# A change to a kernel

A Trainium2 kernel in raw Bass. Each change is traced through the code before it is run; then its result is given, and at the end why.

## The inputs

From the reference program:

~~~python
kernel_name = 'mk_adj_resnorm_d2_adj_r2_b2a982'
~~~

The reference program's inputs, by name, type and shape:

~~~text
x: float32 [64, 128, 384]
adj: bool [64, 128, 128]
L0_gnn_Wq: float32 [384, 384]
L0_gnn_bq: float32 [384]
L0_gnn_Wk: float32 [384, 384]
L0_gnn_bk: float32 [384]
L0_gnn_Wv: float32 [384, 384]
L0_gnn_bv: float32 [384]
L0_gnn_Wf: float32 [384, 384]
L0_gnn_bf: float32 [384]
L1_gnn_W: float32 [12, 384, 32]
L1_gnn_b: float32 [32]
L1_gnn_w_src: float32 [12, 32, 1]
L1_gnn_w_dst: float32 [12, 32, 1]
L1_gnn_H_w: float32 [384, 384]
L1_gnn_H_b: float32 [384]
~~~

## The kernel

This version passes the check below. Parts that the changes do not touch are left out, as marked.

~~~python
import math
from contextlib import ExitStack
import concourse.bass as bass
from concourse import mybir
F32 = mybir.dt.float32
F32R = mybir.dt.float32r
BF16 = mybir.dt.bfloat16
F16 = mybir.dt.float16
U8 = mybir.dt.uint8
ALU = mybir.AluOpType
ACT = mybir.ActivationFunctionType
AX = mybir.AxisListType
GRAPHS, N, D = 64, 128, 384
PAIRS = GRAPHS // 2
C = D // 128
H0 = 6
E0 = D // H0
H1 = 12
E1 = D // H1
# ... lines 20 to 25 stand in the diff
DONE_BY_DMA = 16
SMALL = 5
class Signal:
    def __init__(self, sem, stage, unit, back=0):
        self.sem, self.stage, self.unit, self.back = sem, stage, unit, back
class Turn:
# ... lines 32 to 37 left out
    def count(self, step, turns):
        turns -= self.behind
        if not self.loop:
            self.counts.add((turns, step.unit, step.back))
            return max(min(self.t + turns, PAIRS) * step.unit - step.back, 0)
        return self.registers[turns, step.unit, step.back]
    def now(self, step):
        return self.count(step, 1 - step.stage)
    def prev(self, step):
        return self.count(step, -step.stage)
# ... lines 48 to 52 left out
    def late(self, stage, function, *which):
        if self.runs(stage, 1):
            self.behind = 1
            function(*which)
            self.behind = 0
    def starts(self, stage):
        return not self.loop and self.pair(stage) == 0
# ... lines 60 to 87 left out
        step = readers[users[i]]
# ... lines 89 to 92 left out
def two_layer_graph_attention(nc, x, x_t, adj, weights, biases, row_biases, out):
    with ExitStack() as ctx:
        def sb(name, shape, dt=F32):
            return ctx.enter_context(nc.sbuf_tensor(name, shape, dt))
        def signal(name, stage, unit=2):
            return Signal(ctx.enter_context(nc.semaphore(name)), stage, unit)
        def pair_of(name, stage):
            sem = ctx.enter_context(nc.semaphore(name))
            return [Signal(sem, stage, 2, 1 - g) for g in range(2)]
        w_hi = {n: sb(f"{n}_hi", [128, C, D], F32R) for n in WEIGHTS}
        w_lo = {n: sb(f"{n}_lo", [128, C, D], F32R) for n in WEIGHTS}
        column = {n: sb(f"{n}_col", [128, C]) for n in ("bq", "bk", "bv")}
        rows = {n: sb(f"{n}_rows", [128, size]) for n, size in
                (("b1", E1), ("w_sd", 2 * D))}
        ident = sb("ident", [128, 128])
        ident_bf = sb("ident_bf", [128, 128], BF16)
# ... lines 109 to 114 stand in the diff
        xt_hi = sb("xt_hi", [128, C, 2 * N], F32R)
        xt_lo = sb("xt_lo", [128, C, 2 * N], F32R)
        x_raw = sb("x_raw", [128, 2, D])
        adj0 = sb("adj0", [128, 2, N], U8)
# ... lines 119 to 121 left out
        q_hi = sb("q_hi", [128, C, 2 * N], F32R)
        q_lo = sb("q_lo", [128, C, 2 * N], F32R)
        k_hi = sb("k_hi", [128, C, 2 * N], F32R)
        k_lo = sb("k_lo", [128, C, 2 * N], F32R)
# ... lines 126 to 129 left out
        p0t_hi = sb("p0t_hi", [128, 2, H0 * N], F16)
        p0t_lo = sb("p0t_lo", [128, 2, H0 * N], F16)
        ctx_rcp = sb("ctx_rcp", [128, 2, H0])
        ctx_n = sb("ctx_n", [128, 2, D])
        ctx_hi = sb("ctx_hi", [128, 2, C, N], F32R)
        ctx_lo = sb("ctx_lo", [128, 2, C, N], F32R)
# ... lines 136 to 138 left out
        rstd = sb("rstd", [128, 2, 1])
        shift0 = sb("shift0", [128, 2, 1])
        x1 = sb("x1", [128, 2, D])
        x1_kept = sb("x1_kept", [128, 2, D])
# ... lines 143 to 149 stand in the diff
        sd_res = sb("sd_res", [128, 2, 2, H1])
        sd_parts = sb("sd_parts", [128, 2, 2, 64], BF16)
        sd_t = sb("sd_t", [128, 2, N], BF16)
        dst_row = sb("dst_row", [128, 2, H1, N], BF16)
        z = sb("z", [128, 2, H1 * N])
        z_max = sb("z_max", [128, 2, H1])
        p1_hi = sb("p1_hi", [128, 2, DMA_HEADS * N], F16)
        p1_lo = sb("p1_lo", [128, 2, DMA_HEADS * N], F16)
        p1t_hi = sb("p1t_hi", [128, 2, H1 * N], F16)
        p1t_lo = sb("p1t_lo", [128, 2, H1 * N], F16)
        f_rcp = sb("f_rcp", [128, 2, H1])
# ... lines 161 to 174 left out
        zp = ctx.enter_context(nc.psum_tensor("zp", [128, 3, 512], F32))
        fp = ctx.enter_context(nc.psum_tensor("fp", [128, 512], F32))
        w_loaded = {n: signal(f"{n}_loaded", 0, 1) for n in WEIGHTS}
        w_hi_ready = {n: signal(f"{n}_hi_ready", 0, 1) for n in WEIGHTS}
        w_lo_ready = {n: signal(f"{n}_lo_ready", 0, 1) for n in WEIGHTS}
        small_loaded = signal("small_loaded", 0, 1)
# ... lines 181 to 186 stand in the diff
        ones_ready = signal("ones_ready", 0, 1)
        heads_ready = signal("heads_ready", 0, 1)
        flat_ready = signal("flat_ready", 0, 1)
        consts_ready = signal("consts_ready", 0, 1)
        fills_ready = signal("fills_ready", 0, 1)
        passed = ctx.enter_context(nc.semaphore("passed"))
        xt_loaded = signal("xt_loaded", -1, DONE_BY_DMA)
        x_loaded = signal("x_loaded", -1, DONE_BY_DMA)
        adj0_loaded = signal("adj0_loaded", -1, DONE_BY_DMA)
        xt_split = signal("xt_split", -1)
        xt_hi_made = signal("xt_hi_made", -1)
        adj1_loaded = signal("adj1_loaded", 0, DONE_BY_DMA)
        mask0_ready = signal("mask0_ready", 0)
        qk_mm = [signal(f"qk_mm{j}", 0) for j in range(C)]
        qk_hi = [signal(f"qk_hi{j}", 0) for j in range(C)]
        qk_lo = [signal(f"qk_lo{j}", 0) for j in range(C)]
        sc_mm, sc_masked = pair_of("sc_mm", 0), pair_of("sc_masked", 0)
        sc_min, sc_exp = pair_of("sc_min", 0), pair_of("sc_exp", 0)
        v_mm, v_r = pair_of("v_mm", 0), pair_of("v_r", 0)
        v_done = [pair_of(f"v_done{i}", 0) for i in range(3)]
        pt_mm = [pair_of(f"pt_mm{k}", 0) for k in range(2)]
        pt_hi = [pair_of(f"pt_hi{k}", 0) for k in range(2)]
        pt_lo = [pair_of(f"pt_lo{k}", 0) for k in range(2)]
        ctx_mm, ctx_inv, ctx_ready = pair_of("ctx_mm", 0), pair_of("ctx_inv", 0), pair_of("ctx_ready", 0)
        ct_mm, ct_hi, ct_lo = pair_of("ct_mm", 0), pair_of("ct_hi", 0), pair_of("ct_lo", 0)
        pr_mm, y_ready, y_stats = pair_of("pr_mm", 0), pair_of("y_ready", 0), pair_of("y_stats", 0)
        y_mom, y_var, y_rstd = pair_of("y_mom", 0), pair_of("y_var", 0), pair_of("y_rstd", 0)
        x1_ready = pair_of("x1_ready", 0)
# ... lines 215 to 223 stand in the diff
        sdt_mm, sd_copied = signal("sdt_mm", 1), signal("sd_copied", 1)
        dst_flat = [signal(f"dst_flat{g}", 1, DONE_BY_DMA) for g in range(2)]
        z_mm, z_maxed = pair_of("z_mm", 1), pair_of("z_maxed", 1)
        z_copied, z_leaky = pair_of("z_copied", 1), pair_of("z_leaky", 1)
        z_sub, z_exp = pair_of("z_sub", 1), pair_of("z_exp", 1)
        w1_hi, w1_lo = pair_of("w1_hi", 1), pair_of("w1_lo", 1)
        wt_turned = [signal(f"wt_turned{g}", 1, 2 * DONE_BY_DMA) for g in range(2)]
        wt_mm, wt_hi, wt_lo = pair_of("wt_mm", 2), pair_of("wt_hi", 2), pair_of("wt_lo", 2)
        f_mm, f_inv, f_norm = pair_of("f_mm", 2), pair_of("f_inv", 2), pair_of("f_norm", 2)
        f_min, f_exp = pair_of("f_min", 2), pair_of("f_exp", 2)
        f_elu, f_diff, f_gated = pair_of("f_elu", 2), pair_of("f_diff", 2), pair_of("f_gated", 2)
        y2_ready, y2_stats, y2_mom = pair_of("y2_ready", 2), pair_of("y2_stats", 2), pair_of("y2_mom", 2)
        y2_var, y2_rstd, out_ready = pair_of("y2_var", 2), pair_of("y2_rstd", 2), pair_of("out_ready", 2)
        stored = [signal(f"stored{g}", 2, DONE_BY_DMA) for g in range(2)]
        norm0_shift, norm1_shift = pair_of("norm0_shift", 0), pair_of("norm1_shift", 2)
        readers = {"sdt": sd_copied}
        for j in range(C):
            readers[f"qk{j}"] = qk_lo[j]
        for g in range(2):
            readers.update({f"v{g}": v_r[g], f"h{g}": h_raw[g], f"g{g}": g_tanh[g], f"pr{g}": y_ready[g],
                            f"sc{g}": sc_masked[g], f"z{g}": z_leaky[g], f"ctx{g}": ctx_ready[g],
                            f"f{g}": f_norm[g], f"x1t{g}": x1t_l[g], f"ct{g}": ct_lo[g]})
            readers[f"wt{g}"] = wt_lo[g]
            readers.update({f"pt{g}{half}": pt_lo[half][g] for half in range(2)})
        def lin_bank(user):
            return lin[bank_of(user)]
        def tp_bank(user):
            return tp[bank_of(user)]
        staging = {"Wq": z[:, 0, 0:C * D], "Wk": z[:, 1, 0:C * D],
                   "Wv": p0[:, :, :].rearrange("p g n -> p (g n)")[:, 0:C * D],
                   "Wf": prod[:, :, :].rearrange("p g n -> p (g n)")[:, 0:C * D],
                   "W1": p1t_lo[:, :, :].rearrange("p g n -> p (g n)").bitcast(F32)[:, 0:C * D]}
        staging["Hw"] = staging["Wq"]
# ... lines 257 to 262 left out
        def _(sp):
            for i, n in enumerate(("bf", "Hb")):
                sp.dma_start(bias_row[:, i, :], row_biases[n].unsqueeze(0)).then_inc(bias_row_loaded.sem, 16)
            for n in ("Wq", "Wk", "Wv"):
                sp.dma_start(staging[n], weights[n]).then_inc(w_loaded[n].sem, 16)
            def other_loads():
                for n in ("bq", "bk", "bv"):
                    sp.dma_start(column[n][:, :], biases[n]).then_inc(small_loaded.sem, 16)
                for n in ("Wf", "W1"):
                    sp.dma_start(staging[n], weights[n]).then_inc(w_loaded[n].sem, 16)
                for n in rows:
                    sp.dma_start(rows[n][:, :], row_biases[n].partition_broadcast(128)).then_inc(small_loaded.sem, 16)
                sp.wait_ge(w_lo_ready["Wq"].sem, 1)
                sp.dma_start(staging["Hw"], weights["Hw"]).then_inc(w_loaded["Hw"].sem, 16)
                sp.wait_ge(bias_split.sem, 6)
                sp.dma_start(bias_rows[0:3, :, :], bias_parts[0:1, :, :, :]).then_inc(bias_loaded.sem, 16)
            def body(turn):
# ... lines 280 to 296 left out
                def targets_flat():
                    sp.wait_ge(sd_copied.sem, now(sd_copied))
                    turn.apart()
                    for g in range(2):
                        sp.wait_ge(z_mm[g].sem, prev(z_mm[g]))
                        turn.apart()
                        sp.dma_start(dst_row[3 * H1:3 * H1 + 3, g, :, :],
                                     sd_t[64:64 + 3 * H1, g, :]).then_inc(dst_flat[g].sem, 16)
# ... lines 305 to 343 left out
        def _(pe):
            def product(bank, left_hi, left_lo, right_hi, right_lo, opens=True):
                passes = [(left_hi, right_hi), (left_hi, right_lo), (left_lo, right_hi)]
                for k in range(C):
                    for i, (a, b) in enumerate(passes):
                        last = pe.matmul(bank, a(k), b(k), start=(opens and k == 0 and i == 0),
# ... lines 350 to 355 left out
            def body(turn):
# ... lines 357 to 361 left out
                def queries_keys(j):
# ... lines 363 to 368 left out
                    for i, n in enumerate(("Wq", "Wk")):
                        last = product(bank[:, 2 * N * i:2 * N * (i + 1)],
# ... lines 371 to 373 left out
                    last.then_inc(qk_mm[j].sem, 2)
                def x1_transposes(g):
# ... lines 376 to 378 left out
                    for k in range(C):
                        last = pe.transpose(bank[:, 128 * k:128 * (k + 1)], x1[:, g, 128 * k:128 * (k + 1)], ident[:, :])
                    last.then_inc(x1t_mm[g].sem, 1)
                def bias_product(bank, i):
                    pe.matmul(bank[:, 0:D], ones_bf[:, :], bias_rows[:, i, :], start=True, stop=False)
                def hidden(g):
                    bank_free(LIN_USERS, f"h{g}")
                    pe.wait_ge(x1t_l[g].sem, now(x1t_l[g]))
                    if turn.starts(1):
                        pe.wait_ge(w_lo_ready["W1"].sem, 1)
                    rows_product(lin_bank(f"h{g}"), lambda k: x1t_hi[:, g, k, :], lambda k: x1t_lo[:, g, k, :],
                                 "W1", True).then_inc(h_mm[g].sem, 1)
                def values(g):
# ... lines 392 to 395 left out
                    rows_product(lin_bank(f"v{g}"), lambda k: xt_hi[:, k, N * g:N * (g + 1)],
                                 lambda k: xt_lo[:, k, N * g:N * (g + 1)], "Wv", True).then_inc(v_mm[g].sem, 1)
                def gate_rows(g):
                    bank_free(LIN_USERS, f"g{g}")
                    pe.wait_ge(x1t_l[g].sem, now(x1t_l[g]))
                    if turn.starts(1):
                        pe.wait_ge(w_lo_ready["Hw"].sem, 1)
                    bias_product(lin_bank(f"g{g}"), 1)
                    rows_product(lin_bank(f"g{g}"), lambda k: x1t_hi[:, g, k, :], lambda k: x1t_lo[:, g, k, :],
                                 "Hw", False).then_inc(g_mm[g].sem, 1)
                def source_target_transposes():
                    pe.wait_ge(sd_3.sem, now(sd_3))
                    bank_free(TP_USERS, "sdt")
                    for g in range(2):
                        last = pe.transpose(tp_bank("sdt")[:, :].bitcast(BF16)[:, N * g:N * (g + 1)],
                                            sd_parts[:, g, :, :].rearrange("p a b -> p (a b)"), ident_bf[:, :])
                    last.then_inc(sdt_mm.sem, 2)
                def values_bias():
                    pe.wait_ge(w_lo_ready["Wf"].sem, 1)
# ... lines 415 to 423 stand in the diff
                    own = slice(N * g, N * (g + 1))
                    for j in range(C):
                        for i, (q, k) in enumerate(((q_hi, k_hi), (q_hi, k_lo), (q_lo, k_hi))):
                            for half in range(2):
                                p = slice(64 * half, 64 * half + 64)
                                last = pe.matmul(zp[:, half, N * j:N * (j + 1)], q[p, j, own], k[p, j, own],
                                                 start=(j == 0 and i == 0), stop=(i == 2), skip_group_check=True)
                    last.then_inc(sc_mm[g].sem, 1)
                def weights0_transposes(g, half):
# ... lines 433 to 435 left out
                    for i in range(3):
                        c = N * (3 * half + i)
                        last = pe.transpose(bank[:, N * i:N * (i + 1)], p0[:, g, c:c + N], ident[:, :])
                    last.then_inc(pt_mm[half][g].sem, 1)
# ... lines 440 to 445 stand in the diff
                        if h % 3 == 0:
                            pe.wait_ge(pt_lo[h // 3][g].sem, now(pt_lo[h // 3][g]))
                        head = 2 * (h % 3) + h // 3
                        o = fp[:, (E0 + 1) * head:(E0 + 1) * (head + 1)]
                        hi, lo = p0t_hi[:, g, N * h:N * (h + 1)], p0t_lo[:, g, N * h:N * (h + 1)]
                        for i in range(3):
                            pe.matmul(o, hi, v_part[i][:, g, head, :], start=(h == 0 and i == 0), stop=False,
                                      skip_group_check=True)
                        for i in range(2):
                            last = pe.matmul(o, lo, v_part[i][:, g, head, :], start=False, stop=(i == 1),
                                             skip_group_check=True)
                    last.then_inc(ctx_mm[g].sem, 1)
                def context_transposes(g):
# ... lines 459 to 461 left out
                    for k in range(C):
                        last = pe.transpose(bank[:, 128 * k:128 * (k + 1)], ctx_n[:, g, 128 * k:128 * (k + 1)], ident[:, :])
                    last.then_inc(ct_mm[g].sem, 1)
                def project(g):
# ... lines 466 to 469 left out
                    bias_product(lin_bank(f"pr{g}"), 0)
                    rows_product(lin_bank(f"pr{g}"), lambda k: ctx_hi[:, g, k, :], lambda k: ctx_lo[:, g, k, :],
                                 "Wf", False).then_inc(pr_mm[g].sem, 1)
                def attention1(g):
# ... lines 474 to 478 left out
                    m = mask1[:, g:g + 1, :].to_broadcast([128, 4, N])
# ... lines 480 to 483 left out
                    for b in range(3):
                        last = pe.matmul(zp[:, b, :], sd_t[:, g, :], flat_rows[:, 512 * b:512 * (b + 1)],
                                         start=False, stop=True)
                    last.then_inc(z_mm[g].sem, 1)
                def weights1_transposes(g):
# ... lines 489 to 491 left out
                    for i in range(PE_HEADS):
                        last = pe.transpose(bank[:, N * i:N * (i + 1)], z[:, g, N * i:N * (i + 1)], ident[:, :])
                    last.then_inc(wt_mm[g].sem, 1)
# ... lines 495 to 513 stand in the diff
                turn.late(2, attend1, 0, 2)
                turn.late(1, hidden, 1)
                turn.late(0, weights0_transposes, 0, 1)
                turn.late(0, weights0_transposes, 0, 0)
# ... lines 518 to 548 left out
        def _(act):
            def weight_high(n):
                act.wait_ge(w_loaded[n].sem, 16)
# ... lines 552 to 556 left out
            def other_weights():
                act.wait_ge(small_loaded.sem, 16 * SMALL)
                act.activation(column["bq"][:, :], column["bq"][:, :], ACT.Copy, scale=-SCALE0).then_inc(bq_ready.sem, 1)
                act.wait_ge(bq_ready.sem, 1)
                act.activation(x1t_hi[:, 0, :, :], column["bv"][:, :].unsqueeze(2).to_broadcast([128, C, N]),
                               ACT.Copy).then_inc(bv_ready.sem, 1)
                for n in ("Wf", "W1", "Hw"):
                    weight_high(n)
                act.wait_ge(heads_ready.sem, 4)
                for g in range(2):
                    act.activation(dst_row[0:36, g, :, :], row_head[:, :].unsqueeze(2).to_broadcast([36, H1, N]),
                                   ACT.Copy).then_inc(flat_ready.sem, 1)
            def body(turn):
                now, prev = turn.now, turn.prev
                def queries_keys(j):
                    act.wait_ge(qk_mm[j].sem, now(qk_mm[j]))
                    act.wait_ge(sc_mm[1].sem, prev(sc_mm[1]))
                    bank = lin_bank(f"qk{j}")
# ... lines 575 to 577 left out
                def x1_high(g):
                    act.wait_ge(x1t_mm[g].sem, now(x1t_mm[g]))
                    act.wait_ge(g_mm[g].sem, prev(g_mm[g]))
                    act.wait_ge(h_mm[g].sem, prev(h_mm[g]))
                    act.activation(x1t_hi[:, g, :, :].rearrange("p c n -> p (c n)"), tp_bank(f"x1t{g}")[:, 0:D],
                                   ACT.Copy).then_inc(x1t_h[g].sem, 1)
                def hidden_tanh(g):
                    act.wait_ge(h_mm[g].sem, now(h_mm[g]))
                    act.wait_ge(sd_prod[g].sem, prev(sd_prod[g]))
                    act.activation(th[:, g, :], lin_bank(f"h{g}")[:, 0:D], ACT.Tanh).then_inc(h_tanh[g].sem, 1)
                def hidden_part1(g):
                    act.wait_ge(h_raw[g].sem, now(h_raw[g]))
# ... lines 590 to 599 stand in the diff
                    act.activation(v_part[0][:, g, :, 0:E0],
                                   lin_bank(f"v{g}")[:, 0:D].rearrange("p (a e) -> p a e", a=H0),
                                   ACT.Copy).then_inc(v_done[0][g].sem, 1)
                def value_part2(g):
                    act.wait_ge(v_r[g].sem, now(v_r[g]))
                    act.activation(v_part[1][:, g, :, 0:E0], v_res[:, g, :].rearrange("p (a e) -> p a e", a=H0),
                                   ACT.Copy).then_inc(v_done[1][g].sem, 1)
                def source_target_copy():
# ... lines 608 to 611 left out
                    act.activation(sd_t[:, :, :].rearrange("p g n -> p (g n)"),
                                   tp_bank("sdt")[:, :].bitcast(BF16)[:, 0:2 * N], ACT.Copy)\
                        .then_inc(sd_copied.sem, 2)
                def gate_tanh(g):
                    act.wait_ge(g_mm[g].sem, now(g_mm[g]))
                    act.wait_ge(f_gated[g].sem, now(f_gated[g]))
                    act.activation(gate[:, g, :], lin_bank(f"g{g}")[:, 0:D], ACT.Tanh, scale=0.5)\
                        .then_inc(g_tanh[g].sem, 1)
                def gate_quarter(g):
                    act.wait_ge(g_tanh[g].sem, now(g_tanh[g]))
                    act.activation(gate[:, g, :], gate[:, g, :], ACT.Copy, bias=0.25, scale=0.25)\
                        .then_inc(g_plus[g].sem, 1)
                def scores_exp(g):
                    act.wait_ge(sc_min[g].sem, now(sc_min[g]))
                    for h in range(H0):
                        last = act.activation(p0[:, g, N * h:N * (h + 1)], p0[:, g, N * h:N * (h + 1)], ACT.Exp,
                                              bias=p0_min[:, g, h:h + 1], scale=-1.0)
                    last.then_inc(sc_exp[g].sem, 1)
                def z_copy(g):
# ... lines 631 to 633 left out
                    act.activation(z[:, g, :], zp[:, :, :].rearrange("p b n -> p (b n)"), ACT.Copy)\
                        .then_inc(z_copied[g].sem, 1)
                def weights0_high(g, half):
                    act.wait_ge(pt_mm[half][g].sem, now(pt_mm[half][g]))
                    act.wait_ge(ctx_mm[g].sem, prev(ctx_mm[g]))
                    act.activation(p0t_hi[:, g, 3 * N * half:3 * N * (half + 1)], tp_bank(f"pt{g}{half}")[:, 0:3 * N],
                                   ACT.Copy, scale=PSCALE).then_inc(pt_hi[half][g].sem, 1)
                def context_high(g):
                    act.wait_ge(ct_mm[g].sem, now(ct_mm[g]))
                    act.wait_ge(pr_mm[g].sem, prev(pr_mm[g]))
                    act.activation(ctx_hi[:, g, :, :].rearrange("p c n -> p (c n)"), tp_bank(f"ct{g}")[:, 0:D],
                                   ACT.Copy).then_inc(ct_hi[g].sem, 1)
# ... lines 646 to 654 left out
                def weights1_high(g):
                    act.wait_ge(z_exp[g].sem, now(z_exp[g]))
                    act.wait_ge(wt_turned[g].sem, prev(wt_turned[g]))
                    act.activation(p1_hi[:, g, :], z[:, g, PE_HEADS * N:], ACT.Copy).then_inc(w1_hi[g].sem, 1)
                def turned1_high(g):
                    act.wait_ge(wt_mm[g].sem, now(wt_mm[g]))
                    act.wait_ge(f_mm[g].sem, prev(f_mm[g]))
                    act.activation(p1t_hi[:, g, 0:PE_HEADS * N], tp_bank(f"wt{g}")[:, :], ACT.Copy)\
# ... lines 663 to 671 left out
                def next_x_high():
                    act.wait_ge(xt_loaded.sem, now(xt_loaded))
                    for j in range(C):
# ... lines 675 to 677 left out
                    act.activation(xt_hi[:, :, :].rearrange("p c n -> p (c n)"),
                                   xt_raw[:, :, :].rearrange("p c n -> p (c n)"), ACT.Copy).then_inc(xt_hi_made.sem, 2)
# ... lines 680 to 684 left out
                turn.step(0, queries_keys, 0)
                turn.late(1, gate_tanh, 0)
                turn.late(0, context_high, 0)
                turn.late(1, z_copy, 0)
# ... lines 689 to 698 stand in the diff
                turn.late(0, norm0, 0)
                turn.late(1, weights1_high, 0)
                turn.step(0, queries_keys, 2)
                turn.step(1, x1_high, 0)
# ... lines 703 to 720 left out
                turn.late(1, gate_quarter, 1)
                turn.step(2, elu_exp, 0)
            turns(act, passed, body, other_weights)
        @block.vector
# ... lines 725 to 730 stand in the diff
            dve.memset(sd_parts[:, :, 1, 3 * H1:], 0.0)
            dve.memset(ones_bf[:, :], 1.0)
            dve.memset(bias_rows[:, :, :], 0.0)
            dve.memset(dst_row[:, :, :, :], 0.0)
            dve.memset(log_scale[:, :], math.log(PSCALE))
            dve.memset(half_neg[:, :], -0.5).then_inc(fills_ready.sem, 1)
            def weight_low(n):
                dve.wait_ge(w_hi_ready[n].sem, 1)
                hi, lo = (w[n][:, :, :].rearrange("p c d -> p (c d)") for w in (w_hi, w_lo))
                if n == "Wq":
                    low = dve.scalar_tensor_tensor(out=lo, in0=staging[n], scalar=-SCALE0, in1=hi.bitcast(F32),
                                                   op0=ALU.mult, op1=ALU.subtract)
                else:
                    low = dve.tensor_tensor(lo, staging[n], hi.bitcast(F32), ALU.subtract)
                low.then_inc(w_lo_ready[n].sem, 1)
            for n in ("Wq", "Wk", "Wv"):
                weight_low(n)
            dve.wait_ge(fills_ready.sem, 1)
            def other_weights():
                dve.wait_ge(small_loaded.sem, 16 * SMALL)
                dve.wait_ge(bias_row_loaded.sem, 32)
                dve.wait_ge(bq_ready.sem, 1)
# ... lines 753 to 759 stand in the diff
                def queries_keys(j):
                    dve.wait_ge(qk_hi[j].sem, now(qk_hi[j]))
                    dve.wait_ge(sc_mm[1].sem, prev(sc_mm[1]))
                    bank = lin_bank(f"qk{j}")
                    dve.scalar_tensor_tensor(out=q_lo[:, j, :], in0=bank[:, 0:2 * N],
                                             scalar=column["bq"][:, j:j + 1], in1=q_hi[:, j, :].bitcast(F32),
                                             op0=ALU.add, op1=ALU.subtract)
                    dve.scalar_tensor_tensor(out=k_lo[:, j, :], in0=bank[:, 2 * N:4 * N],
                                             scalar=column["bk"][:, j:j + 1], in1=k_hi[:, j, :].bitcast(F32),
                                             op0=ALU.add, op1=ALU.subtract).then_inc(qk_lo[j].sem, 2)
                def x1_low(g):
                    dve.wait_ge(x1t_h[g].sem, now(x1t_h[g]))
                    dve.wait_ge(g_mm[g].sem, prev(g_mm[g]))
                    dve.wait_ge(h_mm[g].sem, prev(h_mm[g]))
                    dve.tensor_tensor(x1t_lo[:, g, :, :].rearrange("p c n -> p (c n)"), tp_bank(f"x1t{g}")[:, 0:D],
                                      x1t_hi[:, g, :, :].rearrange("p c n -> p (c n)").bitcast(F32), ALU.subtract)\
                        .then_inc(x1t_l[g].sem, 1)
                def value_residue(g):
                    dve.wait_ge(v_done[0][g].sem, now(v_done[0][g]))
                    dve.wait_ge(v_done[2][g].sem, prev(v_done[2][g]))
                    dve.tensor_tensor(v_res[:, g, :].rearrange("p (a e) -> p a e", a=H0),
                                      lin_bank(f"v{g}")[:, 0:D].rearrange("p (a e) -> p a e", a=H0),
# ... lines 782 to 792 stand in the diff
                                      AX.X, ALU.add).then_inc(sd_sum[g].sem, 1)
                def source_target_part1():
                    dve.wait_ge(sd_sum[0].sem, now(sd_sum[0]))
                    dve.wait_ge(sd_sum[1].sem, now(sd_sum[1]))
                    dve.wait_ge(sdt_mm.sem, prev(sdt_mm))
                    dve.tensor_copy(sd_parts[:, :, :, 0:H1], sd[:, :, :, :]).then_inc(sd_1.sem, 2)
                def source_target_residue():
                    dve.wait_ge(sd_1.sem, now(sd_1))
                    dve.tensor_tensor(sd_res[:, :, :, :], sd[:, :, :, :], sd_parts[:, :, :, 0:H1], ALU.subtract)\
                        .then_inc(sd_r.sem, 2)
                def source_target_part2():
                    dve.wait_ge(sd_r.sem, now(sd_r))
                    dve.tensor_copy(sd_parts[:, :, :, H1:2 * H1], sd_res[:, :, :, :]).then_inc(sd_2.sem, 2)
                def source_target_part3():
                    dve.wait_ge(sd_2.sem, now(sd_2))
                    dve.tensor_tensor(sd_parts[:, :, :, 2 * H1:3 * H1], sd_res[:, :, :, :],
                                      sd_parts[:, :, :, H1:2 * H1], ALU.subtract).then_inc(sd_3.sem, 2)
                def bias_row_parts():
                    dve.wait_ge(bv_mm.sem, 1)
                    dve.tensor_tensor(bias_row[:, 0, :], bias_row[:, 0, :], fp[0:1, 0:D], ALU.add).then_inc(bias_split.sem, 1)
# ... lines 813 to 815 left out
                    dve.tensor_tensor(bias_res[:, :, :], bias_row[:, :, :], bias_parts[:, 0, :, :], ALU.subtract)\
                        .then_inc(bias_split.sem, 1)
                    dve.wait_ge(bias_split.sem, 3)
                    dve.tensor_copy(bias_parts[:, 1, :, :], bias_res[:, :, :]).then_inc(bias_split.sem, 1)
                    dve.wait_ge(bias_split.sem, 4)
                    dve.tensor_tensor(bias_res[:, :, :], bias_res[:, :, :], bias_parts[:, 1, :, :], ALU.subtract)\
# ... lines 822 to 830 stand in the diff
                        dve.wait_ge(pt_mm[half][g].sem, prev(pt_mm[half][g]))
                    dve.tensor_tensor(p0[:, g, :].rearrange("p (b a n) -> p b a n", b=2, a=C),
                                      zp[:, 0:2, 0:C * N].rearrange("p b (a n) -> p b a n", a=C),
                                      mask0[:, g:g + 1, :].unsqueeze(1).to_broadcast([128, 2, C, N]), ALU.add)\
                        .then_inc(sc_masked[g].sem, 1)
                def scores_min(g):
                    dve.wait_ge(sc_masked[g].sem, now(sc_masked[g]))
                    dve.wait_ge(sc_exp[g].sem, prev(sc_exp[g]))
                    dve.tensor_reduce(p0_min[:, g, :], p0[:, g, :].rearrange("p (h n) -> p h n", h=H0), AX.X, ALU.min)\
                        .then_inc(sc_min[g].sem, 1)
                def weights0_low(g, half):
# ... lines 842 to 845 left out
                    dve.scalar_tensor_tensor(out=p0t_lo[:, g, c], in0=bank[:, 0:3 * N], scalar=PSCALE,
                                             in1=p0t_hi[:, g, c], op0=ALU.mult, op1=ALU.subtract)\
                        .then_inc(pt_lo[half][g].sem, 1)
                def context_inverse(g):
                    dve.wait_ge(ctx_mm[g].sem, now(ctx_mm[g]))
                    s = fp[:, 0:H0 * (E0 + 1)].rearrange("p (a e) -> p a e", a=H0)
                    dve.reciprocal(ctx_rcp[:, g, :].unsqueeze(2), s[:, :, E0:]).then_inc(ctx_inv[g].sem, 1)
                def context_norm(g):
                    dve.wait_ge(ctx_inv[g].sem, now(ctx_inv[g]))
                    s = fp[:, 0:H0 * (E0 + 1)].rearrange("p (a e) -> p a e", a=H0)
                    dve.tensor_tensor(ctx_n[:, g, :].rearrange("p (a e) -> p a e", a=H0), s[:, :, 0:E0],
                                      ctx_rcp[:, g, :].unsqueeze(2).to_broadcast([128, H0, E0]), ALU.mult)\
                        .then_inc(ctx_ready[g].sem, 1)
                def context_low(g):
                    dve.wait_ge(ct_hi[g].sem, now(ct_hi[g]))
                    dve.wait_ge(pr_mm[g].sem, prev(pr_mm[g]))
                    dve.tensor_tensor(ctx_lo[:, g, :, :].rearrange("p c n -> p (c n)"), tp_bank(f"ct{g}")[:, 0:D],
                                      ctx_hi[:, g, :, :].rearrange("p c n -> p (c n)").bitcast(F32), ALU.subtract)\
                        .then_inc(ct_lo[g].sem, 1)
                def add_residual(g):
# ... lines 866 to 868 left out
                    dve.tensor_tensor(y[:, g, :], lin_bank(f"pr{g}")[:, 0:D], x_raw[:, g, :], ALU.add).then_inc(y_ready[g].sem, 1)
# ... lines 870 to 876 left out
                def variance0(g):
                    dve.wait_ge(y_mom[g].sem, now(y_mom[g]))
                    dve.tensor_scalar(rstd[:, g, :], moments[:, g, 1:2], EPS, None, ALU.add).then_inc(y_var[g].sem, 1)
                def shift_norm0(g):
                    dve.wait_ge(y_rstd[g].sem, now(y_rstd[g]))
                    dve.wait_ge(x1_ready[g].sem, prev(x1_ready[g]))
                    dve.tensor_scalar(shift0[:, g, :], moments[:, g, 0:1], rstd[:, g, :], -1.0, ALU.mult, ALU.mult)\
                        .then_inc(norm0_shift[g].sem, 1)
                def z_leak(g):
                    dve.wait_ge(z_copied[g].sem, now(z_copied[g]))
                    dve.scalar_tensor_tensor(out=z[:, g, :], in0=zp[:, :, :].rearrange("p b n -> p (b n)"), scalar=0.2,
                                             in1=z[:, g, :], op0=ALU.mult, op1=ALU.max).then_inc(z_leaky[g].sem, 1)
                def z_maxima(g):
                    dve.wait_ge(z_leaky[g].sem, now(z_leaky[g]))
                    dve.wait_ge(z_sub[g].sem, prev(z_sub[g]))
                    dve.tensor_reduce(z_max[:, g, :], z[:, g, :].rearrange("p (a n) -> p a n", a=H1),
                                      AX.X, ALU.max).then_inc(z_maxed[g].sem, 1)
                def turned1_low(g):
                    dve.wait_ge(wt_hi[g].sem, now(wt_hi[g]))
                    dve.wait_ge(f_mm[g].sem, prev(f_mm[g]))
                    dve.tensor_tensor(p1t_lo[:, g, 0:PE_HEADS * N], tp_bank(f"wt{g}")[:, :],
                                      p1t_hi[:, g, 0:PE_HEADS * N], ALU.subtract).then_inc(wt_lo[g].sem, 1)
                def features_inverse(g):
                    dve.wait_ge(f_mm[g].sem, now(f_mm[g]))
                    s = fp[:, 0:H1 * (E1 + 1)].rearrange("p (a e) -> p a e", a=H1)
                    dve.reciprocal(f_rcp[:, g, :].unsqueeze(2), s[:, :, E1:]).then_inc(f_inv[g].sem, 1)
                def features_norm(g):
# ... lines 904 to 912 stand in the diff
                    dve.tensor_scalar(f_neg[:, g, :], f[:, g, :], 0.0, None, ALU.min).then_inc(f_min[g].sem, 1)
                def elu(g):
                    dve.wait_ge(f_exp[g].sem, now(f_exp[g]))
                    dve.scalar_tensor_tensor(out=f[:, g, :], in0=f_neg[:, g, :], scalar=-1.0, in1=f[:, g, :],
                                             op0=ALU.add, op1=ALU.max).then_inc(f_elu[g].sem, 1)
# ... lines 918 to 924 left out
                def variance1(g):
                    dve.wait_ge(y2_mom[g].sem, now(y2_mom[g]))
                    dve.tensor_scalar(rstd2[:, g, :], moments2[:, g, 1:2], EPS / 4, None, ALU.add)\
                        .then_inc(y2_var[g].sem, 1)
                def shift_norm1(g):
                    dve.wait_ge(y2_rstd[g].sem, now(y2_rstd[g]))
                    dve.wait_ge(out_ready[g].sem, prev(out_ready[g]))
                    dve.tensor_scalar(shift1[:, g, :], moments2[:, g, 0:1], rstd2[:, g, :], -1.0, ALU.mult, ALU.mult)\
# ... lines 933 to 996 left out
        def _(pool):
# ... lines 998 to 1004 left out
            for part in range(3):
                pool.wait_ge(heads_ready.sem, 1 + part)
                pool.affine_select(out=row_head[:, :], in_=row_head[:, :], compare_op=ALU.not_equal, fill=1.0,
                                   base=-H1 * part, pattern=[[-1, H1]], channel_multiplier=1)\
# ... lines 1009 to 1013 left out
            def body(turn):
                now, prev = turn.now, turn.prev
                def mask0_bias():
# ... lines 1017 to 1019 left out
                    pool.tensor_scalar(mask0[:, :, :], adj0[:, :, :], -1.0, -MASKED, ALU.add, ALU.mult)\
                        .then_inc(mask0_ready.sem, 2)
                def mask1_bias():
# ... lines 1023 to 1025 left out
                    pool.tensor_scalar(mask1[:, :, :], adj1[:, :, :], -1.0, MASKED, ALU.add, ALU.mult)\
                        .then_inc(mask1_ready.sem, 2)
                def source_target_products(g):
                    pool.wait_ge(h_tanh[g].sem, now(h_tanh[g]))
                    pool.wait_ge(sd_sum[g].sem, prev(sd_sum[g]))
                    pool.tensor_tensor(prod[:, g, :].rearrange("p (s d) -> p s d", s=2),
# ... lines 1032 to 1047 stand in the diff
                                       v_part[1][:, g, :, 0:E0], ALU.subtract).then_inc(v_done[2][g].sem, 1)
                def next_x_low():
                    pool.wait_ge(xt_hi_made.sem, now(xt_hi_made))
                    pool.tensor_tensor(xt_lo[:, :, :].rearrange("p c n -> p (c n)"),
                                       xt_raw[:, :, :].rearrange("p c n -> p (c n)"),
                                       xt_hi[:, :, :].rearrange("p c n -> p (c n)").bitcast(F32), ALU.subtract)\
# ... lines 1054 to 1060 left out
                def z_subtract(g):
                    pool.wait_ge(z_maxed[g].sem, now(z_maxed[g]))
                    zs = z[:, g, :].rearrange("p (a n) -> p a n", a=H1)
                    pool.tensor_tensor(zs, zs, z_max[:, g, :].unsqueeze(2).to_broadcast([128, H1, N]), ALU.subtract)\
                        .then_inc(z_sub[g].sem, 1)
                def weights1_low(g):
                    pool.wait_ge(w1_hi[g].sem, now(w1_hi[g]))
                    pool.wait_ge(wt_turned[g].sem, prev(wt_turned[g]))
                    pool.tensor_tensor(p1_lo[:, g, :], z[:, g, PE_HEADS * N:], p1_hi[:, g, :], ALU.subtract).then_inc(w1_lo[g].sem, 1)
                def features_difference(g):
                    pool.wait_ge(f_elu[g].sem, now(f_elu[g]))
                    pool.wait_ge(x1_copied[g].sem, prev(x1_copied[g]))
                    pool.tensor_tensor(f[:, g, :], f[:, g, :], x1_kept[:, g, :], ALU.subtract).then_inc(f_diff[g].sem, 1)
                def gated_features(g):
                    pool.wait_ge(f_diff[g].sem, now(f_diff[g]))
                    pool.wait_ge(g_plus[g].sem, prev(g_plus[g]))
                    pool.tensor_tensor(f[:, g, :], f[:, g, :], gate[:, g, :], ALU.mult).then_inc(f_gated[g].sem, 1)
                def mix(g):
                    pool.wait_ge(f_gated[g].sem, now(f_gated[g]))
                    pool.wait_ge(x1_copied[g].sem, prev(x1_copied[g]))
                    pool.wait_ge(out_ready[g].sem, prev(out_ready[g]))
                    pool.tensor_tensor(y2[:, g, :], f[:, g, :], x1_kept[:, g, :], ALU.add).then_inc(y2_ready[g].sem, 1)
                turn.late(2, features_difference, 1)
# ... lines 1084 to 1096 stand in the diff
                turn.late(2, deviation1, 1)
                turn.late(0, deviation0, 1)
                turn.step(0, value_part3, 0)
                turn.late(1, weights1_low, 1)
# ... lines 1101 to 1108 left out
def kernel(x, adj, L0_gnn_Wq, L0_gnn_bq, L0_gnn_Wk, L0_gnn_bk, L0_gnn_Wv, L0_gnn_bv, L0_gnn_Wf, L0_gnn_bf,
# ... lines 1110 to 1119 left out
    def chunked(a):
        return np.asarray(a).reshape(C, 128, D).transpose(1, 0, 2).reshape(128, C * D)
    x, adj = np.asarray(x), np.asarray(adj)
    x_d = given("x", x)
    x_t = given("x_t", x.reshape(PAIRS, 2 * N, C, 128).transpose(0, 3, 2, 1))
    adj_d = given("adj", adj)
    weights = {
# ... lines 1127 to 1129 left out
        "Wf": given("Wf", chunked(L0_gnn_Wf)),
# ... lines 1131 to 1145 left out
~~~

## The check

Each version is built for the chip and then run in the instruction-level simulator with its race detector on. The run must end, and the outputs must be finite and agree with the reference within bounds. A version can fail by a data race, a semaphore race, a deadlock, NaN or inf, wrong values, a read of memory that it has not written, or a refusal by the build. The simulator fills memory that was never written with NaN and refuses most reads of bytes that still belong to an earlier tile.

## Change 1, to the kernel above

~~~diff
--- before.py
+++ after.py
@@ -20,6 +20,9 @@
 EPS = 1e-5
 SCALE0 = float(E0) ** -0.5
 MASKED = 9e15
+HALF_TOP = 16384.0
+X1_TOP = 20.0
+assert X1_TOP ** 2 > D
 PSCALE = 16384.0
 PE_HEADS, DMA_HEADS = 4, 8
 WEIGHTS = ("Wq", "Wk", "Wv", "Wf", "W1", "Hw")
@@ -109,6 +112,10 @@
         row_head = sb("row_head", [36, H1], BF16)
         half_neg = sb("half_neg", [128, 1])
         log_scale = sb("log_scale", [128, 1])
+        w1_max = sb("w1_max", [128, 1], BF16)
+        b1_max = sb("b1_max", [128, 1])
+        h_unit = sb("h_unit", [128, 1])
+        h_scale = sb("h_scale", [128, 1])
         bias_rows = sb("bias_rows", [128, 2, D], BF16)
         ones_bf = sb("ones_bf", [128, 128], BF16)
         xt_raw = sb("xt_raw", [128, C, 2 * N])
@@ -143,7 +150,8 @@
         x1t_hi = sb("x1t_hi", [128, 2, C, N], F32R)
         x1t_lo = sb("x1t_lo", [128, 2, C, N], F32R)
         th = sb("th", [128, 2, D])
-        h_part = [sb(f"h_part{i}", [128, 2, H1, E1 + 1], BF16) for i in range(3)]
+        h_both = sb("h_both", [128, 2, H1, 2, E1 + 1], F16)
+        h_part = [h_both[:, :, :, i, :] for i in range(2)]
         h_res = sb("h_res", [128, 2, D])
         prod = sb("prod", [128, 2, 2 * D])
         sd = sb("sd", [128, 2, 2, H1])
@@ -181,6 +189,9 @@
         bv_ready = signal("bv_ready", 0, 1)
         bq_ready = signal("bq_ready", 0, 1)
         bv_mm = signal("bv_mm", 0, 1)
+        tops_found = signal("tops_found", 0, 1)
+        top_mm = signal("top_mm", 0, 1)
+        unit_made = signal("unit_made", 0, 1)
         bias_row_loaded = signal("bias_row_loaded", 0, 1)
         bias_split = signal("bias_split", 0, 1)
         bias_loaded = signal("bias_loaded", 0, 1)
@@ -215,9 +226,9 @@
         mask1_ready = signal("mask1_ready", 1)
         x1_copied = [signal(f"x1_copied{g}", 1, DONE_BY_DMA) for g in range(2)]
         x1t_mm, x1t_h, x1t_l = pair_of("x1t_mm", 1), pair_of("x1t_h", 1), pair_of("x1t_l", 1)
-        h_mm, h_tanh, h_r = pair_of("h_mm", 1), pair_of("h_tanh", 1), pair_of("h_r", 1)
+        h_mm, h_tanh = pair_of("h_mm", 1), pair_of("h_tanh", 1)
         h_raw = pair_of("h_raw", 1)
-        h_done = [pair_of(f"h_done{i}", 1) for i in range(3)]
+        h_done = [pair_of(f"h_done{i}", 1) for i in range(2)]
         g_mm, g_tanh, g_plus = pair_of("g_mm", 1), pair_of("g_tanh", 1), pair_of("g_plus", 1)
         sd_prod, sd_sum = pair_of("sd_prod", 1), pair_of("sd_sum", 1)
         sd_1, sd_r, sd_2, sd_3 = (signal(f"sd_{i}", 1) for i in ("part1", "res", "part2", "part3"))
@@ -415,9 +426,14 @@
                     pe.wait_ge(bv_ready.sem, 2)
                     rows_product(fp, lambda k: x1t_hi[:, 0, k, :], lambda k: x1t_lo[:, 0, k, :],
                                  "Wf", True).then_inc(bv_mm.sem, 1)
+                def hidden_top():
+                    pe.wait_ge(tops_found.sem, 2)
+                    pe.wait_ge(bv_mm.sem, 1)
+                    pe.matmul(fp[:, D:D + 1], ones_bf[:, :], w1_max[:, :], start=True, stop=True).then_inc(top_mm.sem, 1)
                 def scores(g):
                     if turn.starts(0) and g == 0:
                         values_bias()
+                        hidden_top()
                     bank_free(ZP_USERS, f"sc{g}")
                     for j in range(C):
                         pe.wait_ge(qk_lo[j].sem, now(qk_lo[j]))
@@ -440,6 +456,7 @@
                 def attend0(g):
                     if turn.starts(0) and g == 0:
                         pe.wait_ge(bias_split.sem, 1)
+                        pe.wait_ge(unit_made.sem, 1)
                     bank_free(FP_USERS, f"ctx{g}")
                     pe.wait_ge(v_done[2][g].sem, now(v_done[2][g]))
                     for h in range(H0):
@@ -495,19 +512,16 @@
                 def attend1(g, k):
                     if k == 0:
                         bank_free(FP_USERS, f"f{g}")
-                        pe.wait_ge(h_done[2][g].sem, prev(h_done[2][g]))
+                        pe.wait_ge(h_done[1][g].sem, prev(h_done[1][g]))
                         pe.wait_ge(wt_lo[g].sem, now(wt_lo[g]))
                     if k == 1:
                         pe.wait_ge(wt_turned[g].sem, prev(wt_turned[g]))
                     for h in range(4 * k, 4 * k + 4):
                         o = fp[:, (E1 + 1) * h:(E1 + 1) * (h + 1)]
                         hi, lo = p1t_hi[:, g, N * h:N * (h + 1)], p1t_lo[:, g, N * h:N * (h + 1)]
-                        for i in range(3):
-                            pe.matmul(o, hi, h_part[i][:, g, h, :], start=(h == 0 and i == 0), stop=False,
-                                      skip_group_check=True)
-                        for i in range(2):
-                            last = pe.matmul(o, lo, h_part[i][:, g, h, :], start=False, stop=(i == 1),
-                                             skip_group_check=True)
+                        both = o.unsqueeze(1).to_broadcast([128, 2, E1 + 1])
+                        pe.matmul(both, hi, h_both[:, g, h, :, :], start=(h == 0), stop=False, skip_group_check=True)
+                        last = pe.matmul(o, lo, h_part[0][:, g, h, :], start=False, stop=True, skip_group_check=True)
                     if k == 2:
                         last.then_inc(f_mm[g].sem, 1)
                 turn.late(2, attend1, 0, 1)
@@ -590,10 +604,6 @@
                     act.wait_ge(f_mm[g].sem, now(f_mm[g]))
                     act.activation(h_part[0][:, g, :, 0:E1], h_res[:, g, :].rearrange("p (a e) -> p a e", a=H1),
                                    ACT.Copy).then_inc(h_done[0][g].sem, 1)
-                def hidden_part2(g):
-                    act.wait_ge(h_r[g].sem, now(h_r[g]))
-                    act.activation(h_part[1][:, g, :, 0:E1], h_res[:, g, :].rearrange("p (a e) -> p a e", a=H1),
-                                   ACT.Copy).then_inc(h_done[1][g].sem, 1)
                 def value_part1(g):
                     act.wait_ge(v_mm[g].sem, now(v_mm[g]))
                     act.wait_ge(ctx_mm[g].sem, prev(ctx_mm[g]))
@@ -689,10 +699,8 @@
                 turn.step(0, value_part1, 0)
                 turn.late(0, context_high, 1)
                 turn.late(1, hidden_part1, 1)
-                turn.late(1, hidden_part2, 0)
                 turn.late(1, z_copy, 1)
                 turn.late(1, gate_tanh, 1)
-                turn.late(1, hidden_part2, 1)
                 turn.step(0, value_part2, 0)
                 turn.late(1, z_exponent, 0)
                 turn.step(0, queries_keys, 1)
@@ -725,6 +733,7 @@
         def _(dve):
             for i in range(3):
                 dve.memset(v_part[i][:, :, :, E0:], 1.0 if i == 0 else 0.0)
+            for i in range(2):
                 dve.memset(h_part[i][:, :, :, E1:], 1.0 if i == 0 else 0.0)
             dve.memset(sd_parts[:, :, 0, 3 * H1:3 * H1 + 3], 1.0)
             dve.memset(sd_parts[:, :, 0, 3 * H1 + 3:], 0.0)
@@ -753,7 +762,13 @@
                 dve.wait_ge(bv_ready.sem, 1)
                 dve.tensor_tensor(x1t_lo[:, 0, :, :], column["bv"][:, :].unsqueeze(2).to_broadcast([128, C, N]),
                                   x1t_hi[:, 0, :, :].bitcast(F32), ALU.subtract).then_inc(bv_ready.sem, 1)
-                for n in ("Wf", "W1", "Hw"):
+                dve.tensor_reduce(b1_max[:, :], rows["b1"][:, :], AX.X, ALU.max, apply_absolute_value=True)\
+                    .then_inc(tops_found.sem, 1)
+                weight_low("Wf")
+                dve.wait_ge(w_loaded["W1"].sem, 16)
+                dve.tensor_reduce(w1_max[:, :], staging["W1"], AX.X, ALU.max, apply_absolute_value=True)\
+                    .then_inc(tops_found.sem, 1)
+                for n in ("W1", "Hw"):
                     weight_low(n)
             def body(turn):
                 now, prev = turn.now, turn.prev
@@ -782,11 +797,14 @@
                                       v_part[0][:, g, :, 0:E0], ALU.subtract).then_inc(v_r[g].sem, 1)
                 def hidden_raised(g):
                     dve.wait_ge(h_tanh[g].sem, now(h_tanh[g]))
-                    dve.wait_ge(h_done[2][g].sem, prev(h_done[2][g]))
-                    dve.tensor_tensor(h_res[:, g, :].rearrange("p (a e) -> p a e", a=H1),
-                                      lin_bank(f"h{g}")[:, 0:D].rearrange("p (a e) -> p a e", a=H1),
-                                      rows["b1"][:, :].unsqueeze(1).to_broadcast([128, H1, E1]), ALU.add)\
-                        .then_inc(h_raw[g].sem, 1)
+                    dve.wait_ge(h_done[1][g].sem, prev(h_done[1][g]))
+                    if turn.starts(1):
+                        dve.wait_ge(unit_made.sem, 4)
+                    dve.scalar_tensor_tensor(out=h_res[:, g, :].rearrange("p (a e) -> p a e", a=H1),
+                                             in0=lin_bank(f"h{g}")[:, 0:D].rearrange("p (a e) -> p a e", a=H1),
+                                             scalar=h_scale[:, :],
+                                             in1=rows["b1"][:, :].unsqueeze(1).to_broadcast([128, H1, E1]),
+                                             op0=ALU.mult, op1=ALU.add).then_inc(h_raw[g].sem, 1)
                 def source_target_sums(g):
                     dve.wait_ge(sd_prod[g].sem, now(sd_prod[g]))
                     dve.tensor_reduce(sd[:, g, :, :], prod[:, g, :].rearrange("p (s a e) -> p s a e", s=2, a=H1),
@@ -822,9 +840,23 @@
                         .then_inc(bias_split.sem, 1)
                     dve.wait_ge(bias_split.sem, 5)
                     dve.tensor_copy(bias_parts[:, 2, :, :], bias_res[:, :, :]).then_inc(bias_split.sem, 1)
+                def hidden_unit():
+                    dve.wait_ge(top_mm.sem, 1)
+                    dve.wait_ge(tops_found.sem, 2)
+                    dve.scalar_tensor_tensor(out=h_unit[:, :], in0=fp[:, D:D + 1], scalar=1.02 * X1_TOP * C,
+                                             in1=b1_max[:, :], op0=ALU.mult, op1=ALU.add).then_inc(unit_made.sem, 1)
+                    dve.wait_ge(unit_made.sem, 1)
+                    dve.tensor_scalar(h_unit[:, :], h_unit[:, :], 1 / HALF_TOP, 1e-30, ALU.mult, ALU.max)\
+                        .then_inc(unit_made.sem, 1)
+                    dve.wait_ge(unit_made.sem, 2)
+                    dve.reciprocal(h_scale[:, :], h_unit[:, :]).then_inc(unit_made.sem, 1)
+                    dve.wait_ge(unit_made.sem, 3)
+                    dve.tensor_scalar(rows["b1"][:, :], rows["b1"][:, :], h_scale[:, :], None, ALU.mult)\
+                        .then_inc(unit_made.sem, 1)
                 def scores_masked(g):
                     if turn.starts(0) and g == 0:
                         bias_row_parts()
+                        hidden_unit()
                     dve.wait_ge(mask0_ready.sem, now(mask0_ready))
                     dve.wait_ge(sc_mm[g].sem, now(sc_mm[g]))
                     for half in range(2):
@@ -904,9 +936,10 @@
                     dve.wait_ge(f_inv[g].sem, now(f_inv[g]))
                     s = fp[:, 0:H1 * (E1 + 1)].rearrange("p (a e) -> p a e", a=H1)
                     dve.wait_ge(y2_ready[g].sem, prev(y2_ready[g]))
-                    dve.tensor_tensor(f[:, g, :].rearrange("p (a e) -> p a e", a=H1), s[:, :, 0:E1],
-                                      f_rcp[:, g, :].unsqueeze(2).to_broadcast([128, H1, E1]), ALU.mult)\
-                        .then_inc(f_norm[g].sem, 1)
+                    dve.scalar_tensor_tensor(out=f[:, g, :].rearrange("p (a e) -> p a e", a=H1), in0=s[:, :, 0:E1],
+                                             scalar=h_unit[:, :],
+                                             in1=f_rcp[:, g, :].unsqueeze(2).to_broadcast([128, H1, E1]),
+                                             op0=ALU.mult, op1=ALU.mult).then_inc(f_norm[g].sem, 1)
                 def features_negative(g):
                     dve.wait_ge(f_norm[g].sem, now(f_norm[g]))
                     dve.wait_ge(f_elu[g].sem, prev(f_elu[g]))
@@ -1032,16 +1065,11 @@
                                        th[:, g:g + 1, :].to_broadcast([128, 2, D]),
                                        rows["w_sd"][:, :].rearrange("p (s d) -> p s d", s=2), ALU.mult)\
                         .then_inc(sd_prod[g].sem, 1)
-                def hidden_residue(g):
+                def hidden_low(g):
                     pool.wait_ge(h_done[0][g].sem, now(h_done[0][g]))
-                    pool.wait_ge(h_raw[g].sem, now(h_raw[g]))
-                    hs = h_res[:, g, :].rearrange("p (a e) -> p a e", a=H1)
-                    pool.tensor_tensor(hs, hs, h_part[0][:, g, :, 0:E1], ALU.subtract).then_inc(h_r[g].sem, 1)
-                def hidden_part3(g):
-                    pool.wait_ge(h_done[1][g].sem, now(h_done[1][g]))
                     pool.wait_ge(f_mm[g].sem, now(f_mm[g]))
-                    pool.tensor_tensor(h_part[2][:, g, :, 0:E1], h_res[:, g, :].rearrange("p (a e) -> p a e", a=H1),
-                                       h_part[1][:, g, :, 0:E1], ALU.subtract).then_inc(h_done[2][g].sem, 1)
+                    pool.tensor_tensor(h_part[1][:, g, :, 0:E1], h_res[:, g, :].rearrange("p (a e) -> p a e", a=H1),
+                                       h_part[0][:, g, :, 0:E1], ALU.subtract).then_inc(h_done[1][g].sem, 1)
                 def value_part3(g):
                     pool.wait_ge(v_done[1][g].sem, now(v_done[1][g]))
                     pool.tensor_tensor(v_part[2][:, g, :, 0:E0], v_res[:, g, :].rearrange("p (a e) -> p a e", a=H0),
@@ -1084,13 +1112,11 @@
                 turn.late(2, mix, 0)
                 turn.late(2, gated_features, 1)
                 turn.late(2, mix, 1)
-                turn.late(1, hidden_residue, 0)
                 turn.step(0, mask0_bias)
-                turn.late(1, hidden_residue, 1)
-                turn.late(1, hidden_part3, 0)
+                turn.late(1, hidden_low, 0)
                 turn.late(1, z_subtract, 0)
                 turn.late(0, deviation0, 0)
-                turn.late(1, hidden_part3, 1)
+                turn.late(1, hidden_low, 1)
                 turn.late(2, deviation1, 0)
                 turn.late(1, z_subtract, 1)
                 turn.late(1, weights1_low, 0)
~~~

### Trace

1. The hunks, in order.
 - Constants HALF_TOP, X1_TOP and an assert (400 > 384).
 - New SBUF: w1_max (BF16), b1_max, h_unit, h_scale, each [128,1].
 - Three BF16 h_part tiles become one F16 h_both [128,2,12,2,33] with two views.
 - Semaphores tops_found, top_mm and unit_made are new; h_r goes; h_done shrinks to two.
 - PE: hidden_top writes fp column 384; scores calls it; attend0 waits on unit_made; attend1 uses a repeated output AP.
 - ACT: hidden_part2 and its two calls go.
 - DVE: memsets resized; two absolute max reductions; hidden_raised scaled; hidden_unit added; features_norm multiplied by h_unit.
 - Pool: hidden_residue and hidden_part3 become hidden_low.

2. Space. Three tiles of 2*12*33*2 = 1584 bytes make 4752. h_both takes 2*12*2*33*2 = 3168. The four small tiles add about 14 bytes, so the total falls.

3. Who writes the new scalars? b1_max comes from rows["b1"] after `small_loaded` reaches 80, all five loads. w1_max comes from staging["W1"] after `w_loaded["W1"]` reaches 16. Both reductions increment tops_found on DVE, and PE waits for 2, so both are finished. ones_bf was filled before that on DVE, and DVE waits on fills_ready before other_weights. The last memset of a strict FIFO queue carries that increment. These reads have writers.

4. Is the reduction result legal? It is a max, not a sum, into BF16; rounding a nonnegative maximum loses at most about 0.4 percent, and the factor 1.02 covers it. The PE operands of hidden_top are both BF16 in SBUF and the output is FP32 in PSUM.

5. Is the scale sound? |x1| is below 20 and C is 3, so 60 times the sum over 128 partitions of the row maxima bounds |x1 W1|; b1_max is added. Dividing by 16384 keeps h_res inside the F16 range. hidden_raised computes lin*h_scale + b1*h_scale because hidden_unit scales rows["b1"] in place. The ones column stays 1 and is unaffected. features_norm multiplies by h_unit, which restores units. hidden_tanh reads the unscaled lin bank.

6. Chain in hidden_unit: unit_made goes 1, 2, 3, 4, with a DVE wait between each dependent pair. The first hidden_raised waits for 4. The later read of h_unit in features_norm is on the same engine, behind that wait. Only DVE increments unit_made, so its thresholds are unambiguous.

7. Removed h parts. hidden_part1 waits on h_raw and f_mm, then increments h_done[0]. hidden_low waits for that and for f_mm, reads h_res and h_part[0], and increments h_done[1]. PE waits on `h_done[1][g]` prev before attend1, and the next hidden_raised waits on it before rewriting h_res. No printed name still uses h_r or h_done[2], and the readers table uses h_raw. The removed Pool wait on h_raw is implied by h_done[0].

8. The repeated output: `both = o.unsqueeze(1).to_broadcast([128, 2, E1 + 1])` streams 66 columns onto 33 PSUM elements. For heads 1 to 11 start is False. The first visit finds a clear bit and overwrites, the second finds it set and adds; hi*h0 + hi*h1 results. For h=0 start is True. Does the second visit add or overwrite? The Trainium skill's PSUM page says first_mm clears the region, then sets bits while overwriting; it does not say what happens to an element named twice. If both visits overwrite, head 0 loses hi*h0 and its denominator. This remains an open risk of wrong values.

9. Bank fp at the first turn. PE order: values_bias writes fp[:,0:384] and increments bv_mm. Then hidden_top does `pe.wait_ge(tops_found.sem, 2)`, `pe.wait_ge(bv_mm.sem, 1)` and `pe.matmul(fp[:, D:D + 1], ...)`. DVE order in the first scores_masked: bias_row_parts does `dve.wait_ge(bv_mm.sem, 1)` and reads `fp[0:1, 0:D]`; hidden_unit follows with a wait on top_mm. Does anything hold the PE write until the DVE read ends? tops_found comes from other_weights, ahead of the read, and bv_mm=1 releases both engines at the same point. The read's completion is bias_split=1, which PE awaits only in attend0, after the write. top_mm guards only the second DVE read.

10. Do they overlap? Bytes: DVE reads 0 to 1535 of partition 0, and PE writes 1536 to 1539 of all partitions, so the bytes are disjoint. Both are in the same 2 KiB bank, and partition 0 is in quadrant 0, which PE writes too. The Trainium skill's PSUM page states that a TensorE write beside a VectorE access of one bank and quadrant collides even at disjoint columns, and that guarding must go by bank. start=True clears only written bits, so the bias data itself survives. The collision is still unordered.

11. Later uses of fp: attend0 waits for bias_split 1 and unit_made 1, so both DVE reads are finished before context products. That side closes. Deadlock: tops_found needs loads, ACT's bq and bv steps and weight copies, and the weight splits up to Wf, none of which depend on top_mm; hidden_unit gets top_mm from PE before the scores it awaits. No cycle appears in the printed lines.

12. Weighing: the unordered same-bank pair in fp is met at the first scores, released by one semaphore on both sides, before any attend1 runs. The double visit with start=True comes later and depends on unstated behaviour. The forecast is a PSUM bank conflict between hidden_top and the bias_row read, with reservation over whether the detector counts disjoint columns.

Verdict before the run: it fails with a data race (chance of passing: 30 in 100).

### Result

The version was refused by the build.

~~~text
AssertionError: Matmult output 0 (fp): the access pattern [[512, 128], [0, 2], [1, 33]] ([step, count] pairs, steps in elements) names some elements more than once. No semaphore wait can go between two writes of one instruction, and bass does not define which of them stays (an accumulating DMA loses additions). Name each element once, or split the instruction into several, each waiting for the one before to complete.
  line 71, in turns: body(Turn(eng, t, passed, counts))
  line 560, in body: turn.step(2, attend1, 0, 0)
  line 55, in step: function(*which)
  line 523, in attend1: pe.matmul(both, hi, h_both[:, g, h, :, :], start=(h == 0), stop=False, skip_group_check=True)
~~~

## Trying a fix

Step 8 names the repeated output: in attend1, `both` has step 0, count 2 over 33 fp elements, so [[512, 128], [0, 2], [1, 33]] names each twice. Separate matmuls supply distinct elements. Steps 9 and 10 name the unordered fp bank pair; bias_row_parts must therefore also wait for top_mm.

~~~diff
--- before.py
+++ after.py
@@ -520,6 +520,7 @@
                         o = fp[:, (E1 + 1) * h:(E1 + 1) * (h + 1)]
                         hi, lo = p1t_hi[:, g, N * h:N * (h + 1)], p1t_lo[:, g, N * h:N * (h + 1)]
-                        both = o.unsqueeze(1).to_broadcast([128, 2, E1 + 1])
-                        pe.matmul(both, hi, h_both[:, g, h, :, :], start=(h == 0), stop=False, skip_group_check=True)
+                        for i in range(2):
+                            pe.matmul(o, hi, h_part[i][:, g, h, :], start=(h == 0 and i == 0), stop=False,
+                                      skip_group_check=True)
                         last = pe.matmul(o, lo, h_part[0][:, g, h, :], start=False, stop=True, skip_group_check=True)
                     if k == 2:
@@ -828,4 +829,5 @@
                 def bias_row_parts():
                     dve.wait_ge(bv_mm.sem, 1)
+                    dve.wait_ge(top_mm.sem, 1)
                     dve.tensor_tensor(bias_row[:, 0, :], bias_row[:, 0, :], fp[0:1, 0:D], ALU.add).then_inc(bias_split.sem, 1)
                     dve.wait_ge(bias_split.sem, 1)
~~~

Each matmul now names 33 distinct elements, and only the first of head 0 clears bits, so hi*h0, hi*h1 and lo*h0 add up. The wait on top_mm puts both fp reads behind the PE write. It adds no cycle, because hidden_unit already awaited top_mm before the scores. The remaining risk is a fault in the new scaling or F16 parts that the refusal hid; a pass is likelier. Chance of passing: 80 in 100.

The patched version passed the check.

The run confirms that the build accepts the separate matmuls and that the outputs hold in the simulator; the patched version was not run on a chip. The patch cures the repeated output and keeps the two F16 parts, but gives up the single matmul for both. The `top_mm` wait was not tested alone; it holds the bias read behind the matmul of `hidden_top`. Calling `hidden_top` before `values_bias` could also order the pair, but only without its `pe.wait_ge(bv_mm.sem, 1)`: `values_bias` makes that increment, so PE would otherwise wait for its own later work.

## Why change 1 failed

The rule comes from the message: an instruction's output must name each element once, because no semaphore wait can go between two writes of one instruction. It depends neither on start nor on the head. Before the change, each matmul in attend1 wrote `o` once, and accumulation ran across instructions.

For fp, the Trainium skill's PSUM page asks for order by bank and quadrant. Before the change, attend0's wait for bias_split protected the bias read.

On a chip. The build refuses this version, so no program exists and nothing reaches a chip.

The trace in hindsight. Step 8 found the place and went wrong in how it weighed it. It asked only whether the second visit adds or overwrites. It stated as fact that heads 1 to 11 accumulate, which the message leaves undefined, and did not ask whether an output may name an element twice. The printed `to_broadcast` on an output operand, a step of 0, was enough to raise that. Step 12 then placed it behind a run-time conflict, though a refusal at build precedes any run.

The conflict of steps 9 and 10 was not reached by the refused version, so no run shows what the race detector says of it. In the patched version the bias_row read also waits for top_mm, which hidden_top increments when its write completes, so the two accesses are ordered.

To carry over. When a change alters an instruction's output pattern, as in folding several accumulating matmuls into one, write out the output's [step, count] pairs and look for an element named twice: a step of 0 with a count above 1, or rows longer than the step between them. Settle whether the build accepts such an operand before ranking it against faults that need a run.
